# A change to a kernel

A Trainium2 kernel in raw Bass. Each change is traced through the code before it is run; then its result is given, and at the end why.

## The inputs

From the reference program:

~~~python
kernel_name = 'mk_dlrm_tower_d1_rec_r8_34af9f'
~~~

The reference program's inputs, by name, type and shape:

~~~text
dense_ctx: float32 [512, 16]
ids: int32 [512, 24]
tbl_0: float32 [125000, 16]
tbl_1: float32 [1000, 16]
tbl_2: float32 [125000, 16]
tbl_3: float32 [1000, 16]
tbl_4: float32 [125000, 16]
tbl_5: float32 [1000, 16]
tbl_6: float32 [12500, 16]
tbl_7: float32 [1000, 16]
tbl_8: float32 [1250, 16]
tbl_9: float32 [125000, 16]
tbl_10: float32 [1000, 16]
tbl_11: float32 [1000, 16]
tbl_12: float32 [12500, 16]
tbl_13: float32 [1250, 16]
tbl_14: float32 [1000, 16]
tbl_15: float32 [1000, 16]
tbl_16: float32 [1250, 16]
tbl_17: float32 [1000, 16]
tbl_18: float32 [125000, 16]
tbl_19: float32 [12500, 16]
tbl_20: float32 [125000, 16]
tbl_21: float32 [1000, 16]
tbl_22: float32 [1250, 16]
tbl_23: float32 [125000, 16]
W_top1: float32 [208, 512]
b_top1: float32 [512]
W_top2: float32 [512, 256]
b_top2: float32 [256]
W_top3: float32 [256, 1]
L0_rec_W0: float32 [576, 64]
L0_rec_W1: float32 [1536, 64]
L0_rec_W2: float32 [1536, 64]
~~~

## The kernel

This version passes the check below.

~~~python
import concourse.bass as bass
from concourse import mybir
from contextlib import ExitStack
import numpy as np
F32 = mybir.dt.float32
BF16 = mybir.dt.bfloat16
I32 = mybir.dt.int32
ALU = mybir.AluOpType
ACT = mybir.ActivationFunctionType
AX = mybir.AxisListType
B, F, D, H = 512, 24, 16, 64
PARTS = 3
UNIT_B = 64
UNITS = B // UNIT_B
GB = 8
GROUPS = UNIT_B // GB
CG = GROUPS // 2
CHUNK = CG * GB * D
POS = 2 * CHUNK
FH = F // 2
TS = 3
DMA_STEPS = ((3, 6), (6, 9), (9, 12))
PAIRS = F * (F + 1) // 2
PT = 3
PR = PAIRS // PT
W0K = 6
W0R = F * F // W0K
GF = (FH + 1) * GB
SPREAD_STEP = 9
RING = 6
PAD_AT = 9
FIRST_LATE = 2
D_CTX, N1, N2 = 16, 512, 256
M1, M2 = N1 // 128, N2 // 128
C_PAIR, C_SPREAD = 0, PAIRS
C_JOIN = C_SPREAD + TS * 128
C_EYE = C_JOIN + F
C_SEL = C_EYE + 64
C_F32 = 128 + GB
BATCHES = ((0, 6), (6, 2))
def dlrm_tower(nc, a, out):
    ctx = ExitStack()
    with ctx:
        def sb(name, shape, dt=F32):
            return ctx.enter_context(nc.sbuf_tensor(name, shape, dt))
        def ps(name, cols=512):
            return ctx.enter_context(nc.psum_tensor(name, [128, cols], F32))
        def sem(name):
            return ctx.enter_context(nc.semaphore(name))
        lookup = sb("lookup_sb", [128, (UNITS + 1) * FH], I32)
        rows = sb("rows", [128, UNITS, FH], I32)
        sel_f32 = sb("sel_f32", [128, C_SEL])
        sel = sb("sel", [128, C_SEL], BF16)
        cf = sb("cf", [128, C_F32])
        fold = sb("fold", [W0R, W0K, PAIRS])
        w0 = sb("w0", [W0R, W0K, H])
        w0p = sb("w0p", [PR, PT, H])
        w1 = sb("w1", [128, FH, H])
        w2 = sb("w2", [128, FH, H])
        wt1a = sb("wt1a", [128, N1])
        wt1b = sb("wt1b", [H + D_CTX, N1])
        wt2 = sb("wt2", [128, M1, N2])
        wt3 = sb("wt3", [128, M2])
        b1 = sb("b1", [128, M1])
        b2 = sb("b2", [128, M2])
        emb = sb("emb", [128, 2, FH * D])
        rest = sb("rest", [128, FH * D])
        xs = sb("xs", [128, D, 64], BF16)
        xt = sb("xt", [128, 2, POS], BF16)
        xf = sb("xf", [F, POS])
        xf_dram = nc.dram_tensor("xf_dram", (2, F, POS), F32, kind="Internal").ap()
        xspread = sb("xspread", [128, FH - TS, POS])
        xdiag = sb("xdiag", [128, 2, GROUPS, F + 1, GB])
        sq = sb("sq", [PR, PT, 2, CHUNK])
        x1 = sb("x1", [128, 2, POS])
        prod = sb("prod", [128, RING, POS])
        x2 = sb("x2", [128, CHUNK])
        x2t = sb("x2t", [128, CG, 128])
        gram = sb("gram", [128, UNITS * FH * UNIT_B])
        z12 = sb("z12", [128, B])
        z3d = sb("z3d", [H + D_CTX, B])
        h1 = sb("h1", [128, M1, B])
        h2 = sb("h2", [128, M2, B])
        y = sb("y", [1, B])
        spread_ps = [ps(f"spread{i}", POS) for i in range(2)]
        x2_ps, x1_ps, pair_ps, misc = ps("x2_ps"), ps("x1_ps"), ps("pair_ps"), ps("misc")
        misc_bf = misc[:, :].bitcast(BF16)
        ids_in, rows_done, sel_in, sel_done, cf_in = (sem(n) for n in (
            "ids_in", "rows_done", "sel_in", "sel_done", "cf_in"))
        w0_in, w1_in, w2_in, top_in, pad_done, ones_done = (sem(n) for n in (
            "w0_in", "w1_in", "w2_in", "top_in", "pad_done", "ones_done"))
        gathered = [sem("gathered_even"), sem("gathered_odd")]
        split_step, split_done = sem("split_step"), sem("split_done")
        w0p_mm, w0p_done = sem("w0p_mm"), sem("w0p_done")
        xt_mm, xt_done = sem("xt_mm"), sem("xt_done")
        xf_mm, xf_done, xf_stored = sem("xf_mm"), sem("xf_done"), sem("xf_stored")
        spread_in = [sem(f"spread_in{i}") for i in range(len(DMA_STEPS))]
        join_mm, xdiag_done = sem("join_mm"), sem("xdiag_done")
        pair_mm, sq_done = sem("pair_mm"), sem("sq_done")
        x1_mm, x1_done, z1_done = sem("x1_mm"), sem("x1_done"), sem("z1_done")
        spread_mm, prod_done, x2_mm, x2_done = sem("spread_mm"), sem("prod_done"), sem("x2_mm"), sem("x2_done")
        x2t_mm, x2t_done = sem("x2t_mm"), sem("x2t_done")
        gram_mm, gram_done = sem("gram_mm"), sem("gram_done")
        z3_mm, z3_half, z3_done, h1_mm, h1_done = sem("z3_mm"), sem("z3_half"), sem("z3_done"), sem("h1_mm"), sem("h1_done")
        h2_mm, h2_done, y_mm, y_done, stored = (sem(n) for n in ("h2_mm", "h2_done", "y_mm", "y_done", "stored"))
        eye_f = cf[:, 0:128]
        block_mask = cf[:, 128:128 + GB]
        spread_halves = [s[:, CHUNK * c:CHUNK * (c + 1)] for s in spread_ps for c in range(2)]
        pair_banks = [pair_ps[:, :]] + [spread_halves[i] for i in (2, 3, 0, 1, 2)]
        first_pairs = [pair_ps[:, :], x2_ps[:, :]] + spread_halves
        h2_banks = (spread_halves[0:M2], (pair_ps, x1_ps))
        y_banks = (spread_halves[2], misc)
        block = ctx.enter_context(nc.Block())
        def all_units(engine, unit):
            unit(0, 0, True, False)
            with engine.Fori(0, (UNITS - 2) // 2) as i:
                for s in range(2):
                    unit(2 * i + 1 + s, 1 - s, False, False)
            unit(UNITS - 1, 1, False, True)
        @block.sync
        def _(sp):
            sp.dma_start(lookup[:, :], a["lookup"][:, :]).then_inc(ids_in, 16)
            sp.dma_start(fold[:, :, :], a["const_fold"].rearrange("(k p) n -> p k n", p=W0R)).then_inc(w0_in, 16)
            sp.dma_start(w0[:, :, :], a["L0_rec_W0"].rearrange("(k p) o -> p k o", p=W0R)).then_inc(w0_in, 16)
            sp.dma_start(cf[:, :], a["const_f32"][:, :]).then_inc(cf_in, 16)
            for w, name, got in ((w1, "L0_rec_W1", w1_in), (w2, "L0_rec_W2", w2_in)):
                by_step = a[name].rearrange("(q t h) o -> q h t o", q=2, t=FH)
                for q in range(2):
                    sp.dma_start(w[H * q:H * q + H, :, :], by_step[q]).then_inc(got, 16)
            def spread(v, half, is_first):
                sp.wait_ge(xf_done, 2 * v + 2)
                sp.dma_start(xf_dram[half], xf[:, :]).then_inc(xf_stored, 16)
                sp.wait_ge(xf_stored, 16 * v + 16)
                for got, (t0, t1) in zip(spread_in, DMA_STEPS):
                    if not is_first:
                        sp.wait_ge(prod_done, FH * v - (FH - t1))
                    for q in range(2):
                        src = xf_dram[half, FH * q + t0:FH * q + t1, :]
                        sp.dma_start(xspread[H * q:H * q + H, t0 - TS:t1 - TS, :],
                                     src.unsqueeze(0).broadcast_to([H, t1 - t0, POS])).then_inc(got, 16)
            def unit(u, half, is_first, is_last):
                if not is_last:
                    spread(u + 1, 1 - half, False)
            spread(0, 0, True)
            all_units(sp, unit)
            sp.wait_ge(y_done, len(BATCHES))
            sp.dma_start(out.rearrange("b o -> o b"), y[:, :]).then_inc(stored, 16)
            sp.wait_ge(stored, 16)
        @block.gpsimd
        def _(pool):
            pool.wait_ge(ids_in, 16)
            by_unit = lookup[:, :].rearrange("p (u f) -> p u f", f=FH)
            nc.gpsimd.tensor_tensor(rows[:, :, :], by_unit[:, 0:UNITS, :],
                                    by_unit[:, UNITS:, :].broadcast_to([128, UNITS, FH]),
                                    ALU.add).then_inc(rows_done, 1)
            pool.wait_ge(rows_done, 1)
            for u in range(UNITS):
                if u >= 2:
                    pool.wait_ge(split_done, u - 1)
                for f in range(FH):
                    if u == 0 and f == PAD_AT:
                        nc.gpsimd.memset(xs[:, :, PARTS * FH:], 0.0).then_inc(pad_done, 1)
                    nc.gpsimd.indirect_dma_start(
                        out=emb[:, u % 2, D * f:D * (f + 1)], out_offset=None, in_=a["tables"][:, :],
                        in_offset=bass.IndirectOffsetOnAxis(ap=rows[:, u, f:f + 1], axis=0),
                    ).then_inc(gathered[u % 2], 16)
        @block.tensor
        def _(pe):
            def spread(t, half):
                for c in range(2):
                    last = nc.tensor.matmul(spread_ps[t % 2][:, CHUNK * c:CHUNK * (c + 1)],
                                            sel[:, C_SPREAD + 128 * t:C_SPREAD + 128 * (t + 1)],
                                            xt[:, half, CHUNK * c:CHUNK * (c + 1)], start=True, stop=True)
                last.then_inc(spread_mm, 1)
            def back(w, half, t, beside_front):
                if t == 2:
                    pe.wait_ge(x2_done, w + 1)
                    if beside_front:
                        pe.wait_ge(xf_done, 2 * w + 6)
                    for g in range(CG):
                        last = nc.tensor.transpose(misc[:, 128 * g:128 * (g + 1)], x2[:, 128 * g:128 * (g + 1)], eye_f)
                    last.then_inc(x2t_mm, 1)
                if t == 4:
                    pe.wait_ge(x2t_done, w + 1)
                    if beside_front:
                        pe.wait_ge(sq_done, 6 * w + 14)
                    for c, sums in enumerate((misc, pair_ps)):
                        for g in range(CG):
                            for q in range(2):
                                last = nc.tensor.matmul(
                                    sums[H * q:H * q + H, GF * g:GF * g + (FH + q) * GB], x2t[:, g, H * c:H * c + H],
                                    xdiag[:, half, CG * c + g, FH * q:FH * q + FH + q, :].rearrange("p f b -> p (f b)"),
                                    start=True, stop=True)
                        last.then_inc(gram_mm, 1)
            def join(v, half, behind):
                pe.wait_ge(xf_done, 2 * v + 2)
                if behind:
                    pe.wait_ge(gram_done, 2 * v - 2)
                for g in range(GROUPS):
                    last = nc.tensor.matmul(misc[:, F * g:F * (g + 1)], xt[:, half, 128 * g:128 * (g + 1)],
                                            sel[:, C_JOIN:C_JOIN + F], start=True, stop=True)
                last.then_inc(join_mm, 1)
            def front(v, half, t, is_first, behind):
                if t == 0:
                    for d in range(D):
                        for q in range(2):
                            last = nc.tensor.transpose(misc_bf[64 * q:64 * q + 64, UNIT_B * d:UNIT_B * (d + 1)],
                                                       xs[64 * q:64 * q + 64, d, :],
                                                       sel[64 * q:64 * q + 64, C_EYE:C_EYE + 64])
                    last.then_inc(xt_mm, 1)
                if t == 1:
                    pe.wait_ge(xt_done, v + 1)
                    for c in range(2):
                        last = nc.tensor.matmul(misc[64 * c:64 * c + F, :], sel[:, C_JOIN:C_JOIN + F],
                                                xt[:, half, CHUNK * c:CHUNK * (c + 1)], start=True, stop=True)
                    last.then_inc(xf_mm, 1)
                for i in {1: (0,), 2: (1,), 3: (2, 3), 4: (4, 5)}.get(t, ()):
                    if i == 5 and not is_first:
                        pe.wait_ge(sq_done, 6 * v + 2)
                    k, c = i // 2, i % 2
                    nc.tensor.matmul((first_pairs if is_first else pair_banks)[i][0:PR, :],
                                     sel[:, C_PAIR + PR * k:C_PAIR + PR * (k + 1)],
                                     xt[:, half, CHUNK * c:CHUNK * (c + 1)], start=True, stop=True).then_inc(pair_mm, 1)
                if t == 3 and is_first:
                    join(v, half, behind)
                if t in (3, 5, 6):
                    k = (3, 5, 6).index(t)
                    pe.wait_ge(sq_done, 6 * v + 2 * k + 2)
                    if k == 0 and not is_first:
                        pe.wait_ge(x1_done, 4 * v)
                    for c in range(2):
                        last = nc.tensor.matmul(x1_ps[H * c:H * c + H, :], w0p[:, k, :], sq[:, k, c, :],
                                                start=(k == 0), stop=(k == PT - 1))
                    if k == PT - 1:
                        last.then_inc(x1_mm, 1)
                if t == 6 and not is_first:
                    join(v, half, behind)
            g_all = gram[:, :].rearrange("p (u f b) -> p f u b", f=FH, b=UNIT_B)
            def mlp(n, step):
                u0, un = BATCHES[n]
                cols = slice(UNIT_B * u0, UNIT_B * (u0 + un))
                width = UNIT_B * un
                hidden = [bank[:, 0:width] for bank in spread_halves]
                if step == 0:
                    pe.wait_ge(gram_done, 2 * (u0 + un))
                    pe.wait_ge(x1_done, 4 * UNITS)
                    for t in range(0, FH, 2):
                        for s in range(2):
                            last = nc.tensor.matmul(x1_ps[H * s:H * s + H, 0:width], w2[:, t + s, :],
                                                    g_all[:, t + s, u0:u0 + un, :], start=(t == 0), stop=(t == FH - 2))
                    last.then_inc(z3_mm, 1)
                if step == 1:
                    pe.wait_ge(z1_done, u0 + un)
                    if n == 1:
                        pe.wait_ge(y_done, 1)
                    for m in range(M1):
                        nc.tensor.matmul(hidden[m], wt1a[:, 128 * m:128 * (m + 1)], z12[:, cols], start=True, stop=False)
                if step == 2:
                    pe.wait_ge(z3_done, n + 1)
                    for m in range(M1):
                        nc.tensor.matmul(hidden[m], wt1b[:, 128 * m:128 * (m + 1)], z3d[:, cols], start=False,
                                         stop=True).then_inc(h1_mm, 1)
                if 3 <= step < 3 + M1:
                    k = step - 3
                    pe.wait_ge(h1_done, M1 * n + (max(k + 1, M2) if n == 0 else k + 1))
                    for m in range(M2):
                        last = nc.tensor.matmul(h2_banks[n][m][:, 0:width], wt2[:, k, 128 * m:128 * (m + 1)],
                                                h1[:, k, cols], start=(k == 0), stop=(k == M1 - 1))
                        if k == M1 - 1:
                            last.then_inc(h2_mm, 1)
                if step == 3 + M1:
                    for k in range(M2):
                        pe.wait_ge(h2_done, M2 * n + k + 1)
                        last = nc.tensor.matmul(y_banks[n][0:1, 0:width], wt3[:, k:k + 1], h2[:, k, cols],
                                                start=(k == 0), stop=(k == M2 - 1))
                    last.then_inc(y_mm, 1)
            def unit(u, half, is_first, is_last):
                late = FIRST_LATE if is_first else 0
                for t in range(FH):
                    if t == late and not is_last:
                        pe.wait_ge(split_done, u + 2)
                        pe.wait_ge(xdiag_done, u + 1)
                        if is_first:
                            front(u + 1, 1 - half, 0, False, False)
                    pe.wait_ge(prod_done, FH * u + t + 1)
                    if t + 2 < TS:
                        spread(t + 2, half)
                    if 0 <= t - SPREAD_STEP < 2 and not is_last:
                        spread(t - SPREAD_STEP, 1 - half)
                    if t == late and not is_last and not is_first:
                        front(u + 1, 1 - half, 0, False, True)
                    if t == 0 and not is_first:
                        pe.wait_ge(x2_done, u)
                    for c in range(2):
                        last = nc.tensor.matmul(x2_ps[H * c:H * c + H, :], w1[:, t, :],
                                                prod[:, t % RING, CHUNK * c:CHUNK * (c + 1)],
                                                start=(t == 0), stop=(t == FH - 1))
                    last.then_inc(x2_mm, 1)
                    if t > late and not is_last:
                        front(u + 1, 1 - half, t - late, False, not is_first)
                    if not is_first:
                        back(u - 1, 1 - half, t, not is_last)
                    if is_last:
                        for step in MLP_STEPS.get(t, ()):
                            mlp(0, step)
            pe.wait_ge(pad_done, 1)
            pe.wait_ge(w0_in, 32)
            for k in range(PT):
                for r in range(W0K):
                    last = nc.tensor.matmul(misc[0:PR, H * k:H * (k + 1)], fold[:, r, PR * k:PR * (k + 1)], w0[:, r, :],
                                            start=(r == 0), stop=(r == W0K - 1))
            last.then_inc(w0p_mm, 1)
            pe.wait_ge(sel_done, 1)
            pe.wait_ge(cf_in, 16)
            pe.wait_ge(ones_done, 2)
            pe.wait_ge(w0p_done, 1)
            pe.wait_ge(split_done, 1)
            for t in range(7):
                front(0, 0, t, True, False)
            pe.wait_ge(w1_in, 32)
            for t in range(2):
                spread(t, 0)
            pe.wait_ge(w2_in, 32)
            pe.wait_ge(top_in, 16 * 7)
            all_units(pe, unit)
            mlp(0, 5)
            back(UNITS - 1, (UNITS - 1) % 2, 2, False)
            mlp(0, 6)
            back(UNITS - 1, (UNITS - 1) % 2, 4, False)
            mlp(0, 7)
            for step in range(4 + M1):
                mlp(1, step)
        @block.scalar
        def _(act):
            act.dma_start(sel_f32[:, :], a["const_sel"][:, :]).then_inc(sel_in, 16)
            for dst, src in ((wt1a[:, :], a["W_top1"][0:128, :]), (wt1b[:, :], a["W_top1"][128:, :]),
                             (wt2[:, :, :], a["W_top2"].rearrange("(k p) n -> p k n", p=128)), (wt3[:, :], a["W_top3"][:, :]),
                             (b1[:, :], a["b_top1"][:, :]), (b2[:, :], a["b_top2"][:, :]), (z3d[H:, :], a["dense_t"][:, :])):
                act.dma_start(dst, src).then_inc(top_in, 16)
            def copy(o, i):
                return nc.scalar.activation(o, i, ACT.Copy)
            def x2_copy(w):
                act.wait_ge(x2_mm, FH * (w + 1))
                copy(x2[:, :], x2_ps[:, :]).then_inc(x2_done, 1)
            def back(w, t):
                if t == 2:
                    act.wait_ge(x2t_mm, w + 1)
                    copy(x2t[:, :, :].rearrange("p g m -> p (g m)"), misc[:, :]).then_inc(x2t_done, 1)
                if t == 4:
                    for c, bank in enumerate((misc, pair_ps)):
                        act.wait_ge(gram_mm, 2 * w + c + 1)
                        sums = bank[:, 0:CG * GF].rearrange("p (g f b) -> p g f b", g=CG, b=GB)
                        here = gram[:, bass.ds(w * (FH * UNIT_B), FH * UNIT_B)]
                        here = here.rearrange("p (f c g b) -> p c g f b", f=FH, c=2, g=CG)
                        copy(here[:, c], sums[:, :, 0:FH, :])
                        zs = z12[H:2 * H, bass.ds(w * UNIT_B + c * CG * GB, CG * GB)]
                        copy(zs.rearrange("p (g b) -> p g b", g=CG), sums[H:2 * H, :, FH, :]).then_inc(gram_done, 1)
            def front(v, half, t, is_first):
                if t == 0:
                    act.wait_ge(xt_mm, v + 1)
                    copy(xt[:, half, :].rearrange("p (g d b) -> p g d b", g=GROUPS, d=D),
                         misc_bf.rearrange("p (d g b) -> p g d b", d=D, g=GROUPS)).then_inc(xt_done, 1)
                if t == 1 and not is_first:
                    act.wait_ge(xf_stored, 16 * v)
                    act.wait_ge(xf_mm, v + 1)
                    for c in range(2):
                        copy(xf[:, CHUNK * c:CHUNK * (c + 1)], misc[64 * c:64 * c + F, :]).then_inc(xf_done, 1)
                for i in {1: (0,), 2: (1,), 3: (2, 3), 4: (4, 5)}.get(t, ()):
                    if i == 0 and not is_first:
                        act.wait_ge(x1_mm, v)
                    act.wait_ge(pair_mm, 6 * v + i + 1)
                    nc.scalar.activation(sq[:, i // 2, i % 2, :], (first_pairs if is_first else pair_banks)[i][0:PR, :],
                                         ACT.Square).then_inc(sq_done, 1)
                if t == 6:
                    act.wait_ge(x1_mm, v + 1)
                    for c in range(1 if is_first else 2):
                        for q in range(2):
                            copy(x1[H * q:H * q + H, half, CHUNK * c:CHUNK * (c + 1)],
                                 x1_ps[H * c:H * c + H, :]).then_inc(x1_done, 1)
            def mlp(n, step):
                u0, un = BATCHES[n]
                cols = slice(UNIT_B * u0, UNIT_B * (u0 + un))
                width = UNIT_B * un
                if step == 0:
                    act.wait_ge(z3_mm, n + 1)
                    copy(z3d[0:H, cols], x1_ps[H:2 * H, 0:width]).then_inc(z3_half, 1)
                if step == 2:
                    for m in range(M1):
                        act.wait_ge(h1_mm, M1 * n + m + 1)
                        nc.scalar.activation(h1[:, m, cols], spread_halves[m][:, 0:width], ACT.Relu, bias=b1[:, m:m + 1]).then_inc(h1_done, 1)
                if step == 2 + M1:
                    for m in range(M2):
                        act.wait_ge(h2_mm, M2 * n + m + 1)
                        nc.scalar.activation(h2[:, m, cols], h2_banks[n][m][:, 0:width], ACT.Relu,
                                             bias=b2[:, m:m + 1]).then_inc(h2_done, 1)
                if step == 3 + M1:
                    act.wait_ge(y_mm, n + 1)
                    copy(y[:, cols], y_banks[n][0:1, 0:width]).then_inc(y_done, 1)
            def unit(u, half, is_first, is_last):
                late = FIRST_LATE if is_first else 0
                if not is_first:
                    x2_copy(u - 1)
                for t in range(FH):
                    if t >= late and not is_last:
                        front(u + 1, 1 - half, t - late, False)
                    if not is_first:
                        back(u - 1, t)
                    if is_last:
                        for step in MLP_STEPS.get(t, ()):
                            mlp(0, step)
            act.wait_ge(w0p_mm, 1)
            copy(w0p[:, :, :].rearrange("p k o -> p (k o)"), misc[0:PR, 0:PT * H]).then_inc(w0p_done, 1)
            for t in range(7):
                front(0, 0, t, True)
            act.wait_ge(top_in, 16 * 7)
            all_units(act, unit)
            x2_copy(UNITS - 1)
            back(UNITS - 1, 2)
            mlp(0, 6)
            back(UNITS - 1, 4)
            mlp(0, 7)
            for step in range(4 + M1):
                mlp(1, step)
        @block.vector
        def _(dve):
            def split(v, half, step):
                parts = xs[:, :, 0:PARTS * FH].rearrange("p d (s f) -> p s f d", s=PARTS)
                x = emb[:, half, :].rearrange("p (f d) -> p f d", d=D)
                r = rest[:, :].rearrange("p (f d) -> p f d", d=D)
                if step == 0:
                    dve.wait_ge(gathered[half], 8 * FH * (v - half) + 16 * FH)
                    nc.vector.tensor_copy(parts[:, 0], x).then_inc(split_step, 1)
                if step == 1:
                    dve.wait_ge(split_step, 3 * v + 1)
                    nc.vector.tensor_tensor(r, x, parts[:, 0], ALU.subtract).then_inc(split_step, 1)
                if step == 2:
                    dve.wait_ge(split_step, 3 * v + 2)
                    nc.vector.tensor_copy(parts[:, 1], r).then_inc(split_step, 1)
                if step == 3:
                    dve.wait_ge(split_step, 3 * v + 3)
                    nc.vector.tensor_tensor(parts[:, 2], r, parts[:, 1], ALU.subtract).then_inc(split_done, 1)
            def diagonal(v, half):
                dve.wait_ge(join_mm, v + 1)
                shape = [128, GROUPS, F, GB]
                x = misc[:, 0:GROUPS * F].rearrange("p (g f) -> p g f", g=GROUPS)
                nc.vector.tensor_tensor(xdiag[:, half, :, 0:F, :], x.unsqueeze(3).broadcast_to(shape),
                                        block_mask.unsqueeze(1).unsqueeze(1).broadcast_to(shape),
                                        ALU.mult).then_inc(xdiag_done, 1)
            def sum_x1(u, half):
                here = z12[0:H, bass.ds(u * UNIT_B, UNIT_B)].rearrange("p (g b) -> p g b", g=GROUPS)
                nc.vector.tensor_reduce(here, x1[0:H, half, :].rearrange("p (g d b) -> p g b d", g=GROUPS, d=D),
                                        AX.X, ALU.add).then_inc(z1_done, 1)
            def product(u, half, t, is_first):
                if t == 0:
                    dve.wait_ge(x1_done, 4 * u + 4)
                if t < TS:
                    dve.wait_ge(spread_mm, TS * u + t + 1)
                    x = spread_ps[t % 2][:, :]
                else:
                    got = [t0 <= t < t1 for t0, t1 in DMA_STEPS].index(True)
                    dve.wait_ge(spread_in[got], 32 * u + 32)
                    x = xspread[:, t - TS, :]
                if t >= RING or not is_first:
                    dve.wait_ge(x2_mm, FH * u + t - RING + 1)
                nc.vector.tensor_tensor(prod[:, t % RING, :], x, x1[:, half, :], ALU.mult).then_inc(prod_done, 1)
            def unit(u, half, is_first, is_last):
                late = FIRST_LATE if is_first else 0
                for t in range(FH):
                    if t == late and is_first and not is_last:
                        for s in range(4):
                            split(u + 1, 1 - half, s)
                    product(u, half, t, is_first)
                    if t == late and not is_first and not is_last:
                        for s in range(4):
                            split(u + 1, 1 - half, s)
                    if t == (2 if is_first else 2):
                        sum_x1(u, half)
                    if is_last and t == SUM_Z3_STEP:
                        sum_z3(0)
                    if t == DIAGONAL_STEP + is_first and not is_last:
                        diagonal(u + 1, 1 - half)
            def sum_z3(n):
                u0, un = BATCHES[n]
                cols = slice(UNIT_B * u0, UNIT_B * (u0 + un))
                dve.wait_ge(z3_half, n + 1)
                nc.vector.tensor_tensor(z3d[0:H, cols], x1_ps[0:H, 0:UNIT_B * un], z3d[0:H, cols],
                                        ALU.add).then_inc(z3_done, 1)
            dve.wait_ge(sel_in, 16)
            nc.vector.tensor_copy(sel[:, :], sel_f32[:, :]).then_inc(sel_done, 1)
            dve.wait_ge(cf_in, 16)
            for p in range(2):
                nc.vector.tensor_copy(xdiag[:, p, :, F, :],
                                      block_mask.unsqueeze(1).broadcast_to([128, GROUPS, GB])).then_inc(ones_done, 1)
            for s in range(4):
                split(0, 0, s)
            dve.wait_ge(xf_mm, 1)
            for c in range(2):
                nc.vector.tensor_copy(xf[:, CHUNK * c:CHUNK * (c + 1)], misc[64 * c:64 * c + F, :]).then_inc(xf_done, 1)
            diagonal(0, 0)
            dve.wait_ge(x1_mm, 1)
            for q in range(2):
                nc.vector.tensor_copy(x1[H * q:H * q + H, 0, CHUNK:], x1_ps[H:2 * H, :]).then_inc(x1_done, 1)
            all_units(dve, unit)
            sum_z3(1)
DIAGONAL_STEP = 10
MLP_STEPS = {7: (0,), 8: (1,), 9: (2,), 10: (3, 4)}
SUM_Z3_STEP = 9
def constants():
    pairs = [(i, j) for i in range(F) for j in range(i, F)]
    fold = np.zeros((F * F, PAIRS), np.float32)
    add = np.zeros((F, PAIRS), np.float32)
    for m, (i, j) in enumerate(pairs):
        add[i, m] = add[j, m] = 1
        if i != j:
            fold[i * F + j, m] = fold[j * F + i, m] = 0.5
        else:
            fold[i * F:(i + 1) * F, m] = -0.5
            fold[i::F, m] = -0.5
            fold[i * F + i, m] = 1
    spread = np.zeros((F, TS, 128), np.float32)
    for t in range(TS):
        spread[t, t, 0:H] = spread[t + FH, t, H:] = 1
    by_feature = np.concatenate([add, spread.reshape(F, -1), np.eye(F, dtype=np.float32)], axis=1)
    sel = np.zeros((128, C_SEL), np.float32)
    for q in range(2):
        sel[64 * q:64 * q + PARTS * FH, 0:C_EYE] = np.tile(by_feature[FH * q:FH * q + FH], (PARTS, 1))
        sel[64 * q:64 * q + 64, C_EYE:] = np.eye(64)
    const_f32 = np.zeros((128, C_F32), np.float32)
    const_f32[:, 0:128] = np.eye(128)
    const_f32[:, 128:] = np.tile(np.eye(GB), (D, 1))
    return fold, sel, const_f32
def kernel(**inputs):
    import concourse.bacc as bacc
    from concourse.bass_utils import run_bass_kernel_spmd as run
    nc = bacc.Bacc("TRN2", target_bir_lowering=False, num_devices=1)
    arrays = {n: np.ascontiguousarray(x) for n, x in inputs.items()}
    arrays["dense_t"] = np.ascontiguousarray(arrays.pop("dense_ctx").T)
    tables = [arrays.pop(f"tbl_{f}") for f in range(F)]
    first = np.cumsum([0] + [t.shape[0] for t in tables[:-1]]).astype(np.int32)
    arrays["tables"] = np.concatenate(tables, axis=0)
    ids = arrays.pop("ids").reshape(UNITS, UNIT_B, 2, FH).transpose(2, 1, 0, 3).reshape(128, UNITS * FH)
    arrays["lookup"] = np.concatenate([ids, np.repeat(first.reshape(2, FH), UNIT_B, axis=0)], axis=1)
    for name in ("W_top3", "b_top1", "b_top2"):
        arrays[name] = np.ascontiguousarray(arrays[name].reshape(-1, 128).T)
    arrays["const_fold"], arrays["const_sel"], arrays["const_f32"] = constants()
    args = {n: nc.dram_tensor(n, x.shape, mybir.dt.from_np(x.dtype), kind="ExternalInput").ap()
            for n, x in arrays.items()}
    out = nc.dram_tensor("out", (B, 1), F32, kind="ExternalOutput").ap()
    dlrm_tower(nc, args, out)
    r = run(nc, [arrays], core_ids=[0])
    return r.results[0]["out"]
~~~

## The check

Each version is built for the chip and then run in the instruction-level simulator with its race detector on. The run must end, and the outputs must be finite and agree with the reference within bounds. A version can fail by a data race, a semaphore race, a deadlock, NaN or inf, wrong values, a read of memory that it has not written, or a refusal by the build. The simulator fills memory that was never written with NaN and refuses most reads of bytes that still belong to an earlier tile.

## Change 1, to the kernel above

~~~diff
--- before.py
+++ after.py
@@ -26,7 +26,7 @@
 W0K = 6
 W0R = F * F // W0K
 GF = (FH + 1) * GB
-SPREAD_STEP = 9
+SPREAD_STEP = 8
 RING = 6
 PAD_AT = 9
 FIRST_LATE = 2
~~~

### Trace

1. The diff has one hunk: `SPREAD_STEP = 9` becomes 8. It is read only in the tensor block's `unit`: `if 0 <= t - SPREAD_STEP < 2 and not is_last: spread(t - SPREAD_STEP, 1 - half)`. The next unit's `spread(0)` and `spread(1)` move from steps 9 and 10 to steps 8 and 9. Touched: `spread_ps[0]`, `spread_ps[1]`, reads of `xt[:, 1-half]`, and the `spread_mm` increments. No shape, operand or allocation changes.

2. Banks. CG = 4, CHUNK = 4·8·16 = 512, POS = 1024. Each `spread_ps` tensor therefore spans two banks of 512 fp32. `spread_halves[0]` and `[1]` are the banks of `spread_ps[0]`; `[2]` and `[3]` are those of `spread_ps[1]`. For a front that is not first, `pair_banks` for i = 0..5 are `pair_ps`, halves 2, 3, 0, 1, 2.

3. Does the moved spread overwrite data that the product still needs? Within unit u, `spread(2)` into `spread_ps[0]` is issued at t=0 and read by product 2, which brings `prod_done` to FH·u+3. At t=8 the tensor queue has passed `prod_done >= FH*u + 9`. That reader is finished. The last spread in `spread_ps[1]` is read by product 1, finished as well.

4. Is `xt` ready? The front's step 1 waits `xt_done >= v + 1`, at unit step 3 in the first unit and step 1 later. Both precede step 8. The spread's input is written.

5. Does `spread_mm` keep its count? Unit u adds one at t=0 (spread 2) and two for the next unit, in the same order. The vector waits `TS*u + t + 1` are met by the same increments on one queue. No semaphore ambiguity arises.

6. Middle units, for example u=3, v=4: late = 0, so the front's step 6 runs at unit step 6, with `pe.wait_ge(sq_done, 6 * v + 2 * k + 2)` at k=2, i.e. 30. All six squares of v=4 are complete before step 8. The new placement is ordered here. The last unit issues no such spread.

7. First unit, u=0, v=1: late = FIRST_LATE = 2, and `front(u + 1, 1 - half, t - late, ...)` sits at the end of each step. Front step 3 is at t=5, step 4 at t=6, step 5 at t=7, step 6 at t=8. At t=6 the pair matmuls i=4 and i=5 write halves 1 and 2. At t=7 the front waits `sq_done >= 6 + 2 + 2 = 10`, covering squares i=0..3 only (the first front contributed 6).

8. At t=8 the order is: `pe.wait_ge(prod_done, 9)`, then `spread(0, 1)`, then the x2 matmuls, and only then front step 6 with `sq_done >= 12`. The spread's c=1 matmul writes `spread_ps[0][:, 512:1024]`, which is half 1. The scalar engine reads that bank in `Square` for i=4, whose completion brings `sq_done` to 11. Previously step 9 came after the wait for 12; now the write precedes it.

9. Can another edge order them? `prod_done` = 9 needs product 8 of unit 0, which waits `spread_in[1] >= 32` (data of v=0), `x2_mm >= 3`, and earlier `x1_done >= 4`. The vector queue's split of unit 1 waits on gathers. `diagonal(1, 1)` comes at step 11. None of these follows the scalar engine's square i=4 of v=1. The waits at t=2, `split_done >= 2` and `xdiag_done >= 1`, are older. No path from `sq_done` = 11 reaches the spread.

10. Half 0 (i=3) is covered by `sq_done` 10. `spread(1)` at t=9 follows the wait for 12, so half 2 (i=5) is safe. Only half 1 is exposed.

11. The Trainium skill's PSUM page says that TensorE writing a bank × quadrant while ScalarE accesses it is a collision, with no arbitration by the chip. The square reads partitions 0..99, and the spread writes all 128, so the quadrants overlap. Early landing could also corrupt square i=4, but the missing order is met first.

12. Forecast: a data race on `spread_ps[0]`'s second bank in unit 0, step 8, between the scalar `Square` of i=4 and the early `spread(0)`. The absence of order holds on every schedule, even if timing usually lets the read finish first. No deadlock is indicated, since no wait was added or its count changed, and the moved spreads, which hold no wait, only come earlier on the tensor queue.

Verdict before the run: it fails with a data race (chance of passing: 6 in 100).

### Result

The version failed with a data race.

~~~text
PsumBankConflict: PSUM bank conflict (core 0): Activation READ(spread0) and the earlier PE WRITE(spread0) both use PSUM bank 1, partitions 0-31, and nothing orders them: the earlier instruction is PE instruction #140 and engine Activation is only synchronized with PE instructions through #133.
Prior Instruction I-621 :  PE Matmult out=[dt.float32@spread0_set+512:[[1024, 128], [1, 512]]] in=[dt.bfloat16@xt_set+1536:[[2048, 128], [1, 512]], dt.bfloat16@sel_set+300:[[772, 128], [1, 128]]] start_tensor_calc=True stop_tensor_calc=True tile_size=(128, 128) tile_position=(0, 0)  update:S[spread_mm]++1
Current Instruction I-1236 : ACT Activation wait:S[pair_mm]>=11 out=[dt.float32@sq_set+2048:[[3072, 100], [1, 512]]] in=[dt.float32@spread0_set+512:[[1024, 100], [1, 512]], 0, 1, 0] func=ActivationFunctionType.Square  update:S[sq_done]++1
~~~

## Trying a fix

Step 8 found it. `PE Matmult` I-621 (#140) is the c=1 half of the early `spread(0, 1)`, writing `spread0` bank 1. `ACT Activation` I-1236, waiting on `pair_mm` >= 11, is square i=4 of v=1. ScalarE knows PE only through #133.

~~~diff
--- before.py
+++ after.py
@@ -286,4 +286,6 @@
                     if t + 2 < TS:
                         spread(t + 2, half)
+                    if t == SPREAD_STEP and is_first:
+                        pe.wait_ge(sq_done, 6 * u + 12)
                     if 0 <= t - SPREAD_STEP < 2 and not is_last:
                         spread(t - SPREAD_STEP, 1 - half)
~~~

All six squares of v=1 now finish before the first unit's step 8 writes either spread bank. Their pair matmuls are queued by step 6, and the squares need nothing that PE issues later, so count 12 is reachable and no deadlock is expected. Front step 6 already waits for this count later in the same step. Middle units have it from step 6. The remaining risk is a hidden second conflict, which seems small. Chance of passing: 95 in 100.

The patched version passed the check.

The run confirms that the patched version passes the check; it was not run on a chip. The patch cures the fault and keeps `SPREAD_STEP = 8`. For `spread(0, 1)` a wait for 11 would do. Waiting for 12 adds square i=5 and gives up the overlap of that square with this spread and with the x2 matmuls of step 8. Another place to mend is the order in unit 0: that spread could follow front step 6 at t=8.

## Why change 1 failed

The Trainium skill's PSUM page gives the deciding rule: two engines that access one bank × quadrant need an order between them. Before the change, `pe.wait_ge(sq_done, 6 * v + 2 * k + 2)` at k=2, at the end of unit 0's step 8, stood ahead of the spread at step 9.

A chip could be harmed too. The page says that a collision is not arbitrated and that colliding reads mostly return wrong data. A write landing first would replace the pair sums.

The trace in hindsight. The forecast was right. Step 8 decided it, with step 7 supplying the wait for 10 and half 1; both recount correctly. The pair that step 12 named is the pair in the message.

Step 12 adds a guess, "even if timing usually lets the read finish first". The printed code gives no timing for it, and the message calls the PE write the earlier access. Step 9 looked for a path from the square of i=4 to the spread and found none, which holds. The message adds that the square does not wait for the spread either. The passing run of the patched version bears this out: the one wait added before the spread was enough for the check.

To carry over. When a PSUM write is moved earlier by a step in a software pipeline, find the last access by another engine, read or write, to every bank × quadrant that it writes, and the wait that covers that access. Do this separately for the first unit, where a late offset such as `FIRST_LATE` shifts the waits.
